# A change to a kernel

A Trainium2 kernel in raw Bass. Each change is traced through the code before it is run; then its result is given, and at the end why.

## The inputs

From the reference program:

~~~python
kernel_name = 'mk_gnn_resnorm_d1_gnn_r8_40db97'
~~~

The reference program's inputs, by name, type and shape:

~~~text
x: float32 [6250, 128]
src: int32 [100000]
dst: int32 [100000]
edge_type_8: int32 [100000]
node_type_8: int32 [6250]
L0_gnn_w_comp_k: float32 [8, 4]
L0_gnn_w_basis_k: float32 [4, 16384]
L0_gnn_w_comp_q: float32 [8, 4]
L0_gnn_w_basis_q: float32 [4, 16384]
L0_gnn_w_comp_v: float32 [8, 4]
L0_gnn_w_basis_v: float32 [4, 16384]
L0_gnn_w_comp_a: float32 [8, 4]
L0_gnn_w_basis_a: float32 [4, 16384]
L0_gnn_relation_pri: float32 [8, 8]
L0_gnn_relation_att: float32 [8, 8, 16, 16]
L0_gnn_relation_msg: float32 [8, 8, 16, 16]
L0_gnn_loop_weight: float32 [128, 128]
L0_gnn_bias: float32 [128]
~~~

## The kernel

This version passes the check below. Parts that the changes do not touch are left out, as marked.

~~~python
import concourse.bass as bass
from concourse import mybir
from contextlib import ExitStack
def graph_transformer_layer(
    nc: bass.Bass,
    x: bass.AP,
    src: bass.AP,
    dst: bass.AP,
    edge_type: bass.AP,
    node_type: bass.AP,
    comp_k: bass.AP,
    basis_k: bass.AP,
# ... lines 13 to 22 left out
    bias: bass.AP,
    out: bass.AP,
):
    f32, i32, bf16 = mybir.dt.float32, mybir.dt.int32, mybir.dt.bfloat16
    ALU, ACT, AX = mybir.AluOpType, mybir.ActivationFunctionType, mybir.AxisListType
    P = 128
    N, D = x.shape
    E = src.shape[0]
    T, H, DK, _ = rel_att.shape
    NB = comp_k.shape[1]
# ... lines 33 to 35 left out
    BLOCKS = -(-N // P)
    NP = BLOCKS * P
    CB = 7
    CHUNKS = BLOCKS // CB
    CN = CB * P
    HALF = CN // 2
    assert CHUNKS * CB == BLOCKS and CN % 2 == 0 and HALF <= 512
    G = 32
    NBATCH = G // 4
    IL = 16
    IH = G // IL
    TROWS = 112
    TPR = 7
    TILES = TROWS * TPR
# ... lines 50 to 53 left out
    GROUPS = -(-(TILES + BLOCKS - 1) // G)
    IPR = 7
    ITEMS = P * IPR
    assert GROUPS * G <= ITEMS and GROUPS % 2 == 0
    W = D + H
# ... lines 59 to 62 left out
    WORK = 4 * P + 2 * 4 * P + 2 * 4 * D + WR * 4 * W + 2 * IH * P + 3 * IH * P
# ... lines 64 to 70 left out
    with ctx:
# ... lines 72 to 75 left out
        def sem(name):
            return ctx.enter_context(nc.semaphore(name))
# ... lines 78 to 88 left out
        agg = sb("agg", [P, BLOCKS * W])
# ... lines 90 to 96 left out
        kv = sb("kv", [P, 2 * G * 2 * D])
        onehot = sb("onehot", [P, 2 * G * P])
        work = sb("work", [P, WORK])
        seg = sb("seg", [P, 2 * (IH * P + 1)])
        rows8 = sb("rows8", [1, 3 * H * G])
        end_run = sb("end_run", [1, 2 * H * G + 2])
        end_out = sb("end_out", [1, 2 * H * G])
# ... lines 104 to 106 left out
        idx_now = [sb(f"idx_now{r}", [P, G], i32) for r in range(2)]
# ... lines 108 to 110 left out
            def take(self, n, rows=P):
                self.at += n
                assert self.at <= self.size
                return self.tensor[0:rows, self.at - n:self.at]
# ... lines 115 to 118 left out
        wv = s2.take(WR * 4 * W).rearrange("p (r u w) -> p r u w", r=WR, u=4)
# ... lines 120 to 123 left out
        s1 = Space(kv, 2 * G * 2 * D)
# ... lines 125 to 140 left out
        h1 = Space(onehot, 2 * G * P)
# ... lines 142 to 149 left out
        fc = h1.take(IPR * 6).rearrange("p (k c) -> p k c", k=6)
        ic = h1.take(IPR * 3).bitcast(i32).rearrange("p (k c) -> p k c", k=3)
        pad_rows = h1.take(3 * P, PADT).bitcast(i32)
        coef_q = Space(onehot, 2 * G * P, at=2 * G * P - BLOCKS * NB).take(BLOCKS * NB)
        assert h1.at <= 2 * G * P - BLOCKS * NB
        a0 = Space(agg, BLOCKS * W)
        rows3 = a0.take(TPR * 3 * P)
        pairs.append(rows3[:, 0:2 * TILES])
        s0i = rows3.bitcast(i32)
        tdst = s0i[0:TROWS, 0:TPR * P].rearrange("p (c e) -> p c e", c=TPR)
        irows = s0i.rearrange("p (c k e) -> p c k e", c=IPR, k=3)
        irow = s0i.rearrange("p (c f) -> p c f", c=IPR)
        lanes = a0.take(IPR * P).rearrange("p (c e) -> p c e", c=IPR)
        krow = a0.take(3 * ITEMS, 1).rearrange("p (k i) -> p k i", k=3)
        etf = tfl[:, 0:IPR * P].rearrange("p (c e) -> p c e", c=IPR)
        srcf = pairs[0][:, 0:IPR * P].rearrange("p (c e) -> p c e", c=IPR)
        biasr = neg_lane[:, :].rearrange("p (c e) -> p c e", c=IPR)
        hq = Space(onehot, 2 * G * P - BLOCKS * NB, at=G * P)
        Bq = hq.take(NB * D)
        x_q = [hq.take(CN) for _ in range(2)]
        xTq = hq.take(CN)
        s3 = Space(kv, 2 * G * 2 * D)
        x3 = [s3.take(CN) for _ in range(2)]
        xT3 = [s3.take(CN) for _ in range(2)]
        y = [s3.take(CN) for _ in range(2)]
        yo = s3.take(CN)
        anT = s3.take(2 * NB * P).rearrange("p (r b n) -> p r b n", r=2, b=NB)
        rden = s3.take(CB * H).rearrange("p (c h) -> p c h", c=CB)
        factor = [s3.take(NB * CB * H).rearrange("p (b c h) -> p b c h", b=NB, c=CB) for _ in range(2)]
# ... lines 179 to 184 stand in the diff
        PB = [pb(f"pb{i}") for i in range(8)]
        s_const = sem("s_const")
        s_bases_loaded = sem("s_bases_loaded")
        s_last_weights_loaded = sem("s_last_weights_loaded")
        s_comp_loaded = sem("s_comp_loaded")
        s_relations_loaded = sem("s_relations_loaded")
        s_setup = sem("s_setup")
        s_tile_rows = sem("s_tile_rows")
        s_tile_dst = sem("s_tile_dst")
        s_tile_blocks_out = sem("s_tile_blocks_out")
        s_tile_blocks_in = sem("s_tile_blocks_in")
        s_scan = sem("s_scan")
        s_chain = sem("s_chain")
        s_pair_made = sem("s_pair_made")
        s_column = sem("s_column")
        s_item_rows = sem("s_item_rows")
        s_item_blocks = sem("s_item_blocks")
        s_item_keys = sem("s_item_keys")
        s_item_starts = sem("s_item_starts")
        s_lanes_rows = sem("s_lanes_rows")
        s_stage0 = sem("s_stage0")
        s_items_turned = sem("s_items_turned")
        s_items_copied = sem("s_items_copied")
        s_x_loaded = [sem(f"s_x_loaded{r}") for r in range(2)]
        s_node_types_loaded = [sem(f"s_node_types_loaded{r}") for r in range(2)]
        s_x_turned = sem("s_x_turned")
        s_xT_copied = sem("s_xT_copied")
        s_types = sem("s_types")
# ... lines 213 to 224 left out
        s_x_again = [sem(f"s_x_again{r}") for r in range(2)]
        s_x_again_turned = sem("s_x_again_turned")
        s_x_again_copied = sem("s_x_again_copied")
        s_q_product = sem("s_q_product")
        s_q_first = sem("s_q_first")
        s_q_terms = sem("s_q_terms")
        s_indices = [sem(f"s_indices{r}") for r in range(2)]
        s_segments = [sem(f"s_segments{r}") for r in range(2)]
        s_gathered = [[sem(f"s_gathered{r}_{b}") for b in range(NBATCH)] for r in range(2)]
        s_squares = sem("s_squares")
        s_one_hot = sem("s_one_hot")
        s_one_hot_turned = sem("s_one_hot_turned")
        s_spread_copied = sem("s_spread_copied")
        s_edge_queries = sem("s_edge_queries")
        s_products = sem("s_products")
        s_scores = sem("s_scores")
        s_scores_turned = sem("s_scores_turned")
        s_ends_turned = sem("s_ends_turned")
        s_carried_turned = sem("s_carried_turned")
        s_tops_turned = sem("s_tops_turned")
        s_rise_placed = sem("s_rise_placed")
        s_carry_terms = sem("s_carry_terms")
        s_maxima = sem("s_maxima")
        s_weights = sem("s_weights")
        s_rise = sem("s_rise")
        s_rescaled = sem("s_rescaled")
        s_weighted = sem("s_weighted")
        s_item_sums = sem("s_item_sums")
# ... lines 253 to 260 stand in the diff
        s_products_copied = sem("s_products_copied")
        s_block_multiplied = sem("s_block_multiplied")
        s_layer_out = sem("s_layer_out")
        s_residual = sem("s_residual")
        s_stats = sem("s_stats")
# ... lines 266 to 271 stand in the diff
        TERMS = 2 * NB
        XU = ((0, 4), (4, CB))
        def slot_uses(slot):
            return len(range(slot, BLOCKS, SLOTS))
        def copied(n):
            return n * RG + (RG if n < BLOCKS - 1 else 2)
        def stage_of(n, g):
            return stage[:, n % SLOTS, :, :].rearrange("p t (k q c) -> p k t q c", k=2, q=RG)[:, :, :, g, :]
        def bank_of(g):
            return PB[4 + g][:, :].rearrange("p (k t c) -> p k t c", k=2, t=T)
        TILES_AT, STARTS_AT, BIAS_AT, QUERIES_AT = 4, 8, 24, BLOCKS - 4
        COLUMNS_AT = [12, 13, 15, 16, 18, 19, 20]
        ITEMS_AT = [34, 35, 37, 38]
        ITEM_TURNS = [(0, 0, 4), (0, 4, IPR), (1, 0, 4), (1, 4, IPR)]
        MX_SCAN, MX_CARRY, MX_TOP, MX_DIFF, MX = 2, 12, 17, 18, 20
        V3 = 3
        XAT = 3
# ... lines 289 to 295 stand in the diff
        QBANK = [4, 5, 6, 7, 0, 1, 3]
        QGROUPS = [(0, 2), (2, 4), (4, CB)]
        mark = {}
        def weights_of(b):
            return PB[1][:, b % 2 * 4 * H:(b % 2 + 1) * 4 * H].rearrange("p (u h) -> p u h", u=4)
        def known(g):
            return isinstance(g, int)
        def after(engine, s, base, per, k):
            if known(base) and base * per + k <= 0:
                return
            engine.wait_ge(s, base * per + k)
        def hold(engine):
            engine.wait_ge(s_const, 8)
        def hold_apart(engine):
            engine.sem_inc(s_hold, 1)
        @block.vector
        def _(dve):
            n = [0]
            def did(ins, name=None):
                n[0] += 1
                ins.then_inc(s_setup, 1)
                if name:
                    mark[name] = n[0]
                dve.wait_ge(s_setup, n[0])
            v = nc.vector
            did(v.memset(comp, 0.0), "comp_zero")
            did(v.memset(att, 0.0))
            did(v.memset(msg, 0.0), "rel_zero")
            for r in range(2):
# ... lines 325 to 341 left out
            def terms(n):
# ... lines 343 to 345 left out
                for b in range(NB):
                    if b % 2 == 0:
                        dve.wait_ge(s_projected, n * 2 + b // 2 + 1)
                    for kind in range(2):
# ... lines 350 to 352 left out
                        if b == 0:
                            v.tensor_scalar(o, of, c, None, ALU.mult).then_inc(s_terms, 1)
                        else:
                            dve.wait_ge(s_terms, n * TERMS + 2 * (b - 1) + kind + 1)
                            v.scalar_tensor_tensor(o, of, c, o, ALU.mult, ALU.add).then_inc(s_terms, 1)
            def scale_relations():
                dve.wait_ge(s_relations_loaded, 16 * 3 * H)
                a3 = att.rearrange("p (t d) -> p t d", t=T)
                did(v.scalar_tensor_tensor(a3, a3, SCALE, pri.unsqueeze(2).broadcast_to([P, T, RW]),
                                           ALU.mult, ALU.mult), "att")
# ... lines 363 to 382 left out
            def items():
# ... lines 384 to 389 left out
                did(v.tensor_scalar(fc[:, 5, :], fc[:, 1, :], float(P), None, ALU.mult), "item_block")
            def bias_terms():
# ... lines 392 to 398 left out
                for k in range(3):
                    did(v.tensor_copy(bias3[32 * k:32 * k + 32, :], bias_p[32 * k:32 * k + 32, k, :]), "bias")
# ... lines 401 to 444 left out
            def combine(ch):
                for c0, c1 in QGROUPS:
                    for b in range(1, NB):
                        for c in range(c0, c1):
                            if b == 1:
                                dve.wait_ge(s_q_first, ch * CB + c + 1)
                            else:
                                dve.wait_ge(s_q_terms, (ch * CB + c0) * (NB - 1) + (b - 2) * (c1 - c0) + c - c0 + 1)
                            o = q_all[:, bass.ds((ch * CB + c) * D, D)]
                            v.scalar_tensor_tensor(o, PB[QBANK[c]][:, b * D:(b + 1) * D],
                                                   coef_q[:, bass.ds((ch * CB + c) * NB + b, 1)], o,
                                                   ALU.mult, ALU.add).then_inc(s_q_terms, 1)
            combine(0)
            with dve.Fori(1, CHUNKS) as ch:
                combine(ch)
            def rows_of(par, b):
                o = (par * G + b * 4) * 2 * D
                return kv[:, o:o + 4 * 2 * D].rearrange("p (u f) -> p u f", u=4)
            def products(g, par, use, b):
                dve.wait_ge(s_gathered[par][b], use * 64 + 64)
                dve.wait_ge(s_edge_queries, g * NBATCH + b + 1)
                v.tensor_tensor(prod[:, b % 2, :, :], rows_of(par, b)[:, :, 0:D],
                                PB[2 + b % 2][:, :].rearrange("p (u d) -> p u d", u=4), ALU.mult)\
# ... lines 468 to 478 left out
            HG = H * G
# ... lines 480 to 484 left out
            def maxima(g, par, use):
# ... lines 486 to 502 left out
                def carried():
# ... lines 504 to 507 left out
                    step(v.memset(r8[:, 2, :, G - 1:G], -BIG))
# ... lines 509 to 538 left out
                def differences():
# ... lines 540 to 544 left out
                    v.tensor_copy(run_out, ahead[:, G - 1::G])
                    step(v.tensor_scalar(delta, delta, carries[0:1, bass.ds(g * G, 1)], None, ALU.mult))
                    assert k[0] == MX
                return scans, carried, tops, differences
            def weigh(g, par, b):
# ... lines 550 to 552 left out
                v.tensor_tensor(w[:, :, 0:D].rearrange("p u (h k) -> p u h k", h=H),
                                rows.rearrange("p u (h k) -> p u h k", h=H),
                                weights_of(b).unsqueeze(3).broadcast_to([P, 4, H, DK]), ALU.mult)\
                    .then_inc(s_weighted, 1)
            def blocks_of(g, i, count):
                return nc.values_load_multi_w_load_instructions(
                    iblk[0:1, bass.ds(g * G + i, count)], engines=(dve.engine,), min_val=0,
                    max_val=BLOCKS - 1, skip_runtime_bounds_check_because="clamped when written")[1]
            def rescale(g):
                (blk,) = blocks_of(g, 0, 1)
                a = agg[:, bass.ds(blk * W, W)]
                dve.wait_ge(s_rise, g + 1)
                after(dve, s_added, g, G, 0)
                v.tensor_tensor(a[:, 0:D].rearrange("p (h k) -> p h k", h=H),
                                a[:, 0:D].rearrange("p (h k) -> p h k", h=H),
                                rise[:, :].unsqueeze(2).broadcast_to([P, H, DK]), ALU.mult)\
                    .then_inc(s_rescaled, 1)
                v.tensor_tensor(a[:, D:W], a[:, D:W], rise[:, :], ALU.mult).then_inc(s_rescaled, 1)
                dve.wait_ge(s_rescaled, g * 2 + 2)
            def adding(g, halves, banks=SBANKS):
# ... lines 573 to 576 left out
                def add(i):
                    if i % 2 == 0:
                        dve.wait_ge(s_item_sums, g * 2 * NBATCH + i // 2 + 1)
                    after(dve, s_added, g, G, i)
                    a = agg[:, bass.ds(blks[i - first] * W, W)]
                    v.tensor_tensor(a, a, PB[banks[i // 2 % len(banks)]][:, (i % 2) * 256:(i % 2) * 256 + W],
                                    ALU.add).then_inc(s_added, 1)
# ... lines 584 to 626 left out
                            extra[1]()
                            merge(adds, [my_scores])
                        else:
                            merge(adds, [mine] + extra + [my_scores])
            dve.wait_ge(s_stage0, STAGE0)
            group(0, 0, 0, 0)
            group(1, 1, 0, 1)
            with dve.Fori(1, GROUPS // 2) as it:
                group(it * 2, 0, it, 2)
                group(it * 2 + 1, 1, it, 2)
            g = GROUPS - 1
            late = adding(g - 1, ADDS[0] + ADDS[1])
            for k, steps in enumerate(maxima(g, 1, GROUPS // 2 - 1)):
                late[2 * k]()
                late[2 * k + 1]()
                steps()
            late[8]()
            late[9]()
            weigh(g, 1, 0)
            rescale(g)
            weigh(g, 1, 1)
            for b in range(NBATCH):
                merge(adding(g, range(2 * b, 2 * b + 2), LAST_SBANKS), [lambda: weigh(g, 1, b + 2)] if b + 2 < NBATCH else [])
            dve.wait_ge(s_added, GROUPS * G)
            v.memset(eps, EPS)
            def chained(ins, s, base, k):
                ins.then_inc(s, 1)
                dve.wait_ge(s, base + k)
            def products3(ch, par):
# ... lines 656 to 672 stand in the diff
                    dve.wait_ge(s_layer_out, ch * 2 + h + 1)
                    v.scalar_tensor_tensor(y[par][:, c0 * D:c1 * D], PB[4 + 2 * par + h][:, 0:(c1 - c0) * D],
                                           0.0, x3[par][:, c0 * D:c1 * D], ALU.max, ALU.add)\
                        .then_inc(s_residual, 1)
                    dve.wait_ge(s_residual, ch * 2 + h + 1)
                    for c in range(c0, c1):
                        v.bn_stats(stats[:, c, :], y[par][:, c * D:(c + 1) * D]).then_inc(s_stats, 1)
                dve.wait_ge(s_stats, ch * CB + CB)
                after(dve, s_normalised, ch, CB, 0)
# ... lines 682 to 693 stand in the diff
            def stage3(ch, par, first=False, final=False):
                if not final:
                    products3(ch + 1, 1 - par)
                if not first:
                    normalise(ch - 1, 1 - par)
                residual(ch, par)
            products3(0, 0)
            stage3(0, 0, first=True)
            stage3(1, 1)
            with dve.Fori(1, CHUNKS // 2) as it:
# ... lines 704 to 710 stand in the diff
                after(sp, s_x_turned, ch - 1, 2, 0)
                rest = N - (CHUNKS - 1) * CN - (CB - 1) * P if ch == CHUNKS - 1 else P
                xi = x_in[ch % 2].rearrange("p (c d) -> p c d", c=CB)
                sp.dma_start(xi[:, 0:CB - 1, :],
                             x[ch * CN:ch * CN + (CB - 1) * P, :].rearrange("(c p) d -> p c d", p=P))\
                    .then_inc(s_x_loaded[ch % 2], 16)
                sp.dma_start(xi[0:rest, CB - 1, :], x[ch * CN + (CB - 1) * P:ch * CN + (CB - 1) * P + rest, :])\
                    .then_inc(s_x_loaded[ch % 2], 16)
            def types_chunk(ch):
                if ch < 2:
                    sp.wait_ge(s_setup, mark[f"types_zero{ch}"])
                after(sp, s_types, ch - 1, 1, 0)
                many = N - (CHUNKS - 1) * CN if ch == CHUNKS - 1 else CN
                for k in range(3):
                    sp.dma_start(ntype[ch % 2][32 * k:32 * k + T, 0:many],
                                 node_type[ch * CN:ch * CN + many].rearrange("(a n) -> a n", a=1)
                                 .broadcast_to([T, many])).then_inc(s_node_types_loaded[ch % 2], 16)
            x_chunk(0)
            sp.wait_ge(s_setup, mark["comp_zero"])
            for k in range(3):
                for j, w in ((2, comp_a), (3, comp_q)):
                    sp.dma_start(comp[32 * k:32 * k + T, j * NB:(j + 1) * NB], w).then_inc(s_comp_loaded, 16)
            types_chunk(0)
            for kind, w in enumerate((basis_k, basis_v)):
                sp.dma_start(Bkv[:, :, kind, :], w.rearrange("b (i o) -> i b o", o=D)).then_inc(s_bases_loaded, 16)
            sp.wait_ge(s_setup, mark["rel_zero"])
            for h in range(H):
                r = slice(h * DK, (h + 1) * DK)
                c = h * DK % RW
                sp.dma_start(msg.rearrange("p (t d) -> p t d", t=T)[r, :, c:c + DK],
# ... lines 741 to 743 left out
            def x_again(ch, par):
                after(sp, s_x_again_turned, ch - 1, CB, 0)
                hold(sp)
                rest = N - (CHUNKS - 1) * CN - (CB - 1) * P if known(ch) and ch == CHUNKS - 1 else P
                xi = x_q[par].rearrange("p (c d) -> p c d", c=CB)
                sp.dma_start(xi[:, 0:CB - 1, :],
                             x[bass.ds(ch * CN, (CB - 1) * P), :].rearrange("(c p) d -> p c d", p=P))\
                    .then_inc(s_x_again[par], 16)
                sp.dma_start(xi[0:rest, CB - 1, :], x[bass.ds(ch * CN + (CB - 1) * P, rest), :])\
                    .then_inc(s_x_again[par], 16)
            def indices(g, par):
                after(sp, s_scores, g - 2, NBATCH, NBATCH)
                hold(sp)
                sp.dma_start(idx_now[par][:, :], rows_idx[:, bass.ds(g * G, G)]).then_inc(s_indices[par], 16)
            def segments(g, par):
# ... lines 759 to 762 left out
                for i in range(IH):
                    sp.dma_start(seg3[:, i, :], item_bias[bass.ds(g * G + i * IL, IL), :]
                                 .rearrange("(a l) e -> a l e", a=1).broadcast_to([H, IL, P]))\
# ... lines 766 to 790 left out
            with sp.Fori(1, CHUNKS // 2) as it:
                x_again(it * 2, 0)
                x_again(it * 2 + 1, 1)
            x_again(CHUNKS - 1, 0)
            with sp.Fori(1, GROUPS // 2) as it:
                indices(it * 2, 0)
                segments(it * 2, 0)
                indices(it * 2 + 1, 1)
                segments(it * 2 + 1, 1)
            sp.wait_ge(s_weighted, (GROUPS - 1) * NBATCH)
            whole = BLOCKS - 1
            rest = N - whole * P
            def load(ch, par):
                after(sp, s_residual, ch - 1, 2, 0)
                hold(sp)
                last = known(ch) and ch == CHUNKS - 1
                n = CB - 1 if last else CB
                xc = x3[par].rearrange("p (c d) -> p c d", c=CB)
                sp.dma_start(xc[:, 0:n, :],
                             x[bass.ds(ch * CN, n * P), :].rearrange("(c p) d -> p c d", p=P))\
# ... lines 811 to 813 left out
            def store(ch):
                sp.wait_ge(s_normalised, ch * CB + CB)
                hold(sp)
                last = known(ch) and ch == CHUNKS - 1
                n = CB - 1 if last else CB
                oc = yo.rearrange("p (c d) -> p c d", c=CB)
                sp.dma_start(out[bass.ds(ch * CN, n * P), :].rearrange("(c p) d -> p c d", p=P),
                             oc[:, 0:n, :]).then_inc(s_stored, 16)
                if last:
                    sp.dma_start(out[whole * P:N, :], oc[0:rest, n, :]).then_inc(s_stored, 16)
# ... lines 824 to 826 left out
            with sp.Fori(0, CHUNKS // 2 - 1) as it:
                load(it * 2 + 2, 0)
                store(it * 2)
                load(it * 2 + 3, 1)
                store(it * 2 + 1)
# ... lines 832 to 834 left out
            sp.wait_ge(s_stored, 16 * (CHUNKS + 1))
        @block.gpsimd
        def _(pool):
# ... lines 838 to 874 left out
            for k in range(3):
                pool.dma_start(bias_in[32 * k:32 * k + 1, :], bias.rearrange("(a d) -> a d", a=1))\
# ... lines 877 to 881 left out
            pool.dma_start(tfl, tile_blocks.rearrange("(a k) t -> a (k t)", a=1).broadcast_to([P, 2 * TILES]))\
# ... lines 883 to 889 left out
            for k in range(IPR):
# ... lines 891 to 894 left out
                g_.tensor_tensor(pair[:, TILES:2 * TILES], pair[:, 0:TILES], tgap, ALU.mult)\
# ... lines 896 to 914 left out
            did(g_.tensor_scalar(biasr, biasr, 0.0, -BIG, ALU.is_gt, ALU.mult))
            pool.dma_start(item_bias.rearrange("(p c) e -> p c e", c=IPR), biasr).then_inc(s_item_starts, 16)
            for k in range(IPR):
                did(g_.tensor_scalar(lanes[:, k, :], lanes[:, k, :], -1.0, fc[:, 5, k:k + 1],
                                     ALU.mult, ALU.add))
            did(g_.tensor_copy(srcf, irows[:, :, 1, :]))
            did(g_.tensor_copy(etf, irows[:, :, 2, :]))
            did(g_.tensor_scalar(srcf, srcf, float(T), None, ALU.mult))
# ... lines 923 to 933 left out
            did(g_.tensor_tensor(carries[:, 1:], carries[:, 1:], it_[:, 1:], ALU.mult))
            did(g_.tensor_tensor(it_, if_, il_, ALU.subtract))
            did(g_.tensor_scalar(it_, it_, 0.0, None, ALU.is_equal))
            did(g_.tensor_tensor(if_, it_, carries[:, :], ALU.mult))
            did(g_.memset(il_[:, last:], 0.0))
            did(g_.tensor_tensor(il_[:, 0:last], it_[:, 0:last], carries[:, 1:], ALU.mult))
            for k, a in enumerate((if_, carries[:, :], il_)):
                did(g_.tensor_scalar(car[:, k, :], a, -1.0, BIG, ALU.add, ALU.mult))
            g_.memset(end_run[:, :], 0.0).then_inc(s_stage0, 1)
            g_.memset(run_top[:, :], 0.0).then_inc(s_stage0, 1)
            for r in range(2):
                g_.memset(seg[:, (r + 1) * (IH * P + 1) - 1:(r + 1) * (IH * P + 1)], -BIG)\
                    .then_inc(s_stage0, 1)
            pool.wait_ge(s_items_turned, 2 * IPR)
            g_.memset(agg[:, :], 0.0).then_inc(s_stage0, 1)
            for r in range(SLOTS):
                pool.wait_ge(s_table_stored[r], 16 * slot_uses(r))
            def gather(g, par, use):
                after(pool, s_indices[par], use, 16, 16)
                for b in range(NBATCH):
                    after(pool, s_weighted, g - 2, NBATCH, b + 1)
                    hold_apart(pool)
                    for u in range(4):
                        i = b * 4 + u
                        o = (par * G + i) * 2 * D
                        pool.indirect_dma_start(
                            out=kv[:, o:o + 2 * D], out_offset=None, in_=table,
                            in_offset=bass.IndirectOffsetOnAxis(ap=idx_now[par][:, i:i + 1], axis=0))\
                            .then_inc(s_gathered[par][b], 16)
            gather(0, 0, 0)
            gather(1, 1, 0)
# ... lines 965 to 986 stand in the diff
            act.wait_ge(s_setup, mark["comp_zero"])
            for k in range(3):
                for j, w in enumerate((comp_k, comp_v)):
                    act.dma_start(comp[32 * k:32 * k + T, j * NB:(j + 1) * NB], w).then_inc(s_comp_loaded, 16)
            act.wait_ge(s_setup, mark["rel_zero"])
            for h in range(H):
                r = slice(h * DK, (h + 1) * DK)
                c = h * DK % RW
                act.dma_start(att.rearrange("p (t d) -> p t d", t=T)[r, :, c:c + DK],
                              rel_att[:, h, :, :].rearrange("t i j -> i t j")).then_inc(s_relations_loaded, 16)
                with nc.allow_non_contiguous_dma(reason="64 priorities"):
                    act.dma_start(pri[r, :], rel_pri[:, h:h + 1].rearrange("t a -> a t").broadcast_to([DK, T]))\
                        .then_inc(s_relations_loaded, 16)
            def copy_x(ch, u):
                c0, c1 = XU[u]
                act.wait_ge(s_x_turned, ch * 2 + u + 1)
                after(act, s_projected, (ch - 1) * CB + c1, 2, 0)
                a_.activation(xT[:, c0 * P:c1 * P], PB[0][:, 0:(c1 - c0) * P], ACT.Copy).then_inc(s_xT_copied, 1)
            def copy_coefs(ch):
                act.wait_ge(s_coef_product, ch + 1)
                each = (PB[7] if ch == 0 else PB[0])[:, 0:CB * 4 * NB].rearrange("p (c j) -> p c j", c=CB)
                for o, j0, j1 in ((coef_kv, 0, 2 * NB), (ca, 2 * NB, 3 * NB), (coef_q, 3 * NB, 4 * NB)):
                    w = (j1 - j0) * CB
                    cp = a_.activation(o[:, ch * w:(ch + 1) * w].rearrange("p (c j) -> p c j", c=CB),
                                       each[:, :, j0:j1], ACT.Copy)
                cp.then_inc(s_coef_copied, 1)
            def copy_kvT(n):
                act.wait_ge(s_kv_turned, n + 1)
                after(act, s_table_product, n - 1, RG, 0)
                a_.activation(kvT[:, n % 2, :, :].rearrange("p k n -> p (k n)"), PB[1][:, 0:2 * P], ACT.Copy)\
                    .then_inc(s_kvT_copied, 1)
            def copy_table(n, g):
                act.wait_ge(s_table_product, n * RG + g + 1)
                after(act, s_table_stored[n % SLOTS], n // SLOTS, 16, 0)
                a_.activation(stage_of(n, g), bank_of(g), ACT.Copy).then_inc(s_table_copied, 1)
# ... lines 1022 to 1038 left out
            def copy_again(ch, u):
                c0, c1 = 4 * u, min(4 * u + 4, CB)
                act.wait_ge(s_x_again_turned, ch * CB + c1)
                after(act, s_q_product, ch - 1, CB, c1)
                a_.activation(xTq[:, c0 * P:c1 * P], PB[2][:, 0:(c1 - c0) * P], ACT.Copy)\
                    .then_inc(s_x_again_copied, 1)
            def query_first(ch, final=False):
                for c in range(CB):
                    act.wait_ge(s_q_product, ch * CB + c + 1)
                    hold(act)
                    a_.activation(q_all[:, bass.ds((ch * CB + c) * D, D)], PB[QBANK[c]][:, 0:D], ACT.Copy,
                                  scale=coef_q[:, bass.ds((ch * CB + c) * NB, 1)]).then_inc(s_q_first, 1)
                    if not final and c in (3, CB - 1):
                        copy_again(ch + 1, c // 4)
            def first_hot(b):
                after(act, s_one_hot, b, 1, 0)
                hold(act)
                for u in range(4):
                    square = a_.activation(sq[:, u, :], lane[:, :], ACT.Square,
                                           bias=neg_lane[:, bass.ds(b * 4 + u, 1)])
# ... lines 1059 to 1061 left out
                a_.activation(onehot[:, bass.ds(b * (4 * P), 4 * P)], sq[:, :, :].rearrange("p u e -> p (u e)"),
                              ACT.Relu, bias=1.0, scale=-1.0).then_inc(s_one_hot, 1)
# ... lines 1064 to 1072 left out
            with act.Fori(1, CHUNKS - 1) as ch:
# ... lines 1074 to 1078 left out
            def one_hot(g, par, b):
                after(act, s_one_hot, g, NBATCH, b)
                hold(act)
                for u in range(4):
                    square = a_.activation(sq[:, u, :], lane[:, :], ACT.Square,
                                           bias=neg_lane[:, bass.ds(g * G + b * 4 + u, 1)])
# ... lines 1085 to 1087 left out
                o = (par * G + b * 4) * P
                a_.activation(onehot[:, o:o + 4 * P], sq[:, :, :].rearrange("p u e -> p (u e)"), ACT.Relu,
                              bias=1.0, scale=-1.0).then_inc(s_one_hot, 1)
            def evacuate(g, b):
                act.wait_ge(s_one_hot_turned, g * NBATCH + b + 1)
                after(act, s_edge_queries, g, NBATCH, b - 1)
                a_.activation(spread[:, b % 2, :, :].rearrange("p u e -> p (u e)"), PB[0][:, :], ACT.Copy)\
                    .then_inc(s_spread_copied, 1)
            def carry_terms(g):
                after(act, s_maxima, g - 1, MX, MX_CARRY)
                hold(act)
                for k in range(3):
                    a_.activation(rows8[:, k * H * G:(k + 1) * H * G].rearrange("p (h i) -> p h i", h=H),
                                  car[:, k, bass.ds(g * G, G)].unsqueeze(1).broadcast_to([1, H, G]),
                                  ACT.Copy).then_inc(s_carry_terms, 1)
            def exponentials(g, b):
# ... lines 1104 to 1113 left out
                a_.activation(weights_of(b), d, ACT.Exp)
                a_.activation(wv[:, b % WR, :, D:W], d, ACT.Exp).then_inc(s_weights, 1)
            def rise_exp(g):
                act.wait_ge(s_rise_placed, g + 1)
                after(act, s_rescaled, g, 2, 0)
                a_.activation(rise[:, :], PB[7][:, 8:8 + H], ACT.Exp).then_inc(s_rise, 1)
            def group(g, par, prev, final=False):
                for s in range(NBATCH):
# ... lines 1122 to 1127 left out
                    elif prev:
                        for b in WEIGHS[s]:
                            exponentials(g - 1, b)
                    if s + 2 < NBATCH:
                        evacuate(g, s + 2)
                    elif not final:
                        evacuate(g + 1, s + 2 - NBATCH)
                    if s + 3 < NBATCH:
                        if not (known(g) and g == 0):
                            one_hot(g, par, s + 3)
                    elif not final:
                        one_hot(g + 1, 1 - par, s + 3 - NBATCH)
            act.wait_ge(s_q_terms, BLOCKS * (NB - 1))
            for b in range(2):
                evacuate(0, b)
            group(0, 0, False)
            group(1, 1, True)
            with act.Fori(1, GROUPS // 2 - 1) as it:
                group(it * 2, 0, True)
                group(it * 2 + 1, 1, True)
            group(GROUPS - 2, 0, True)
            group(GROUPS - 1, 1, True, final=True)
            carry_terms(GROUPS - 1)
            def copy_x3(ch, par):
                for u, (c0, c1) in enumerate(((0, 4), (4, CB))):
                    act.wait_ge(s_x3_turned, ch * CB + c1)
                    after(act, s_layer_out, ch - 1, 2, 0)
                    a_.activation(xT3[par][:, c0 * P:c1 * P], PB[2 + u][:, 0:(c1 - c0) * P], ACT.Copy)\
                        .then_inc(s_xT3_copied, 1)
            exponentials(GROUPS - 1, 0)
            exponentials(GROUPS - 1, 1)
            rise_exp(GROUPS - 1)
            copy_x3(0, 0)
            for b in range(2, NBATCH):
                exponentials(GROUPS - 1, b)
            def copy_products(ch, par, c):
                act.wait_ge(s_products_turned, ch * CB + c + 1)
                after(act, s_block_multiplied, ch, CB, c - 1)
                k = (par * CB + c) % 2
                a_.activation(anT[:, k, :, :].rearrange("p b n -> p (b n)"), PB[k][:, :], ACT.Copy)\
                    .then_inc(s_products_copied, 1)
            def deviation(ch):
                act.wait_ge(s_mean_var, ch * CB + CB)
                a_.activation(rstd, mv[:, :, 1], ACT.Sqrt, bias=eps[:, 0:1]).then_inc(s_deviation, 1)
            def stage3(ch, par, first=False, final=False):
                for c in range(1, CB):
                    copy_products(ch, par, c)
                    if c == 3 and not first:
                        deviation(ch - 1)
                    if c == XAT + 1 and not final:
                        copy_x3(ch + 1, 1 - par)
                if not final:
                    copy_products(ch + 1, 1 - par, 0)
            copy_products(0, 0, 0)
            stage3(0, 0, first=True)
            stage3(1, 1)
            with act.Fori(1, CHUNKS // 2) as it:
                stage3(it * 2, 0)
# ... lines 1186 to 1191 stand in the diff
            def turn_x(ch, u):
                if u == 0:
                    pe.wait_ge(s_x_loaded[ch % 2], ch // 2 * 32 + 32)
                bank_free()
                c0, c1 = XU[u]
                for c in range(c0, c1):
                    mm = t_.transpose(PB[0][:, (c - c0) * P:(c - c0 + 1) * P], x_in[ch % 2][:, c * D:(c + 1) * D],
                                      ident[:, :])
                mm.then_inc(s_x_turned, 1)
                bank0.append((s_xT_copied, ch * 2 + u + 1))
            def coefficients(ch):
                pe.wait_ge(s_types, ch + 1)
                if ch > 0:
                    bank_free()
                bank = PB[7] if ch == 0 else PB[0]
                for c in range(CB):
                    mm = t_.matmul(bank[:, c * 4 * NB:(c + 1) * 4 * NB], is_type[ch % 2][:, c * P:(c + 1) * P],
                                   comp_s, start=True, stop=True)
                mm.then_inc(s_coef_product, 1)
                if ch > 0:
                    bank0.append((s_coef_copied, ch + 1))
            def turn_items(i):
                a, k0, k1 = ITEM_TURNS[i]
                if i == 0:
                    pe.wait_ge(s_lanes_rows, 1)
                bank_free()
                for k in range(k0, k1):
                    t_.transpose(PB[0][:, (k - k0) * P:(k - k0 + 1) * P], (lanes, srcf)[a][:, k, :],
                                 ident[:, :]).then_inc(s_items_turned, 1)
# ... lines 1221 to 1283 left out
            def query_products(ch, par, use_next=None):
                for c in range(CB):
                    if c % 4 == 0:
                        pe.wait_ge(s_x_again_copied, ch * 2 + c // 4 + 1)
                    done = min(c1 for _, c1 in QGROUPS if c1 > c)
# ... lines 1289 to 1302 left out
            with pe.Fori(1, CHUNKS // 2) as it:
                query_products(it * 2, 0, it)
                query_products(it * 2 + 1, 1, it + 1)
# ... lines 1306 to 1309 left out
            HG = H * G
            def turn(g, par, b):
                pe.wait_ge(s_one_hot, g * NBATCH + b + 1)
                after(pe, s_spread_copied, g, NBATCH, b)
                for u in range(4):
                    o = (par * G + b * 4 + u) * P
                    mm = t_.transpose(PB[0][:, u * P:(u + 1) * P], onehot[:, o:o + P], ident[:, :])
                mm.then_inc(s_one_hot_turned, 1)
            def queries(g, b):
                blks = nc.values_load_multi_w_load_instructions(
                    iblk[0:1, bass.ds(g * G + b * 4, 4)], engines=(pe.engine,), min_val=0,
# ... lines 1321 to 1323 left out
                for u in range(4):
                    mm = t_.matmul(PB[2 + b % 2][:, u * D:(u + 1) * D], spread[:, b % 2, u, :],
                                   q_all[:, bass.ds(blks[u] * D, D)], start=True, stop=True)
# ... lines 1327 to 1355 left out
            def place_rise(g, par):
                pe.wait_ge(s_maxima, g * MX + MX)
                t_.matmul(PB[7][:, 8:8 + H], onehot[0:1, par * G * P:par * G * P + P],
                          run_top[:, 2 * H:3 * H], start=True, stop=True).then_inc(s_rise_placed, 1)
            def sums(g, par, k, banks=SBANKS):
                b, h = k // 2, k % 2
                pe.wait_ge(s_weighted, g * NBATCH + b + 1)
                after(pe, s_added, g, G, min(2 * (k - len(banks)) + 2, 2 * (k - 2) + 2))
                for u in range(2):
                    o = (par * G + 2 * k + u) * P
                    mm = t_.matmul(PB[banks[k % len(banks)]][:, u * 256:u * 256 + W], onehot[:, o:o + P],
# ... lines 1367 to 1396 left out
                        turn_tops(gp)
                    for k in halves[1:]:
                        sums(*whose, k)
            turn(0, 0, 0)
            turn(0, 0, 1)
            queries(0, 0)
            def turn_x3(ch, par, use):
                last = known(ch) and ch == CHUNKS - 1
                pe.wait_ge(s_x3_loaded[par], (use + (2 if last else 1)) * 16)
                after(pe, s_xT3_copied, ch, 2, 0)
                for c in range(CB):
                    t_.transpose(PB[2 + c // 4][:, c % 4 * P:(c % 4 + 1) * P],
                                 x3[par][:, c * D:(c + 1) * D], ident[:, :]).then_inc(s_x3_turned, 1)
            group(0, 0, 0)
            group(1, 1, 1)
            with pe.Fori(1, GROUPS // 2 - 1) as it:
                group(it * 2, 0, 2)
                group(it * 2 + 1, 1, 2)
            group(GROUPS - 2, 0, 2)
            group(GROUPS - 1, 1, 2, final=True)
            g = GROUPS - 1
            turn_scores(g, 1)
            sums(g - 1, 0, 12)
            turn_ends(g)
            sums(g - 1, 0, 13)
            turn_carried(g)
            sums(g - 1, 0, 14)
            turn_tops(g)
# ... lines 1425 to 1437 stand in the diff
                                      anb[par][:, b, c * D:(c + 1) * D], ident[:, :])
                mm.then_inc(s_products_turned, 1)
            def stage3(ch, par, use_next=None):
                for c in range(CB):
                    if c + 1 < CB:
                        turn_products(ch, par, c + 1)
                    elif use_next is not None:
                        turn_products(ch + 1, 1 - par, 0)
                    if c % 4 == 0:
                        pe.wait_ge(s_xT3_copied, ch * 2 + c // 4 + 1)
                        after(pe, s_residual, ch - 1, 2, 0)
                    pe.wait_ge(s_products_copied, ch * CB + c + 1)
                    o = PB[4 + 2 * par + c // 4][:, c % 4 * D:(c % 4 + 1) * D]
                    for b in range(NB):
                        mm = t_.matmul(o, anT[:, (par * CB + c) % 2, b, :], Ba[:, b, :],
                                       start=(b == 0), stop=False)
                    mm.then_inc(s_block_multiplied, 1)
                    t_.matmul(o, xT3[par][:, c * P:(c + 1) * P], Wl[:, :], start=False, stop=False)
                    mm = t_.matmul(o, ones3, bias3, start=False, stop=True)
                    if c in (3, CB - 1):
                        mm.then_inc(s_layer_out, 1)
                    if c == XAT and use_next is not None:
                        turn_x3(ch + 1, 1 - par, use_next)
            turn_products(0, 0, 0)
            pe.wait_ge(s_last_weights_loaded, 16 * 5)
            pe.wait_ge(s_setup, mark["bias"])
            stage3(0, 0, 0)
            stage3(1, 1, 1)
            with pe.Fori(1, CHUNKS // 2 - 1) as it:
                stage3(it * 2, 0, it)
                stage3(it * 2 + 1, 1, it + 1)
# ... lines 1469 to 1492 left out
~~~

## The check

Each version is built for the chip and then run in the instruction-level simulator with its race detector on. The run must end, and the outputs must be finite and agree with the reference within bounds. A version can fail by a data race, a semaphore race, a deadlock, NaN or inf, wrong values, a read of memory that it has not written, or a refusal by the build. The simulator fills memory that was never written with NaN and refuses most reads of bytes that still belong to an earlier tile.

## Change 1, to the kernel above

~~~diff
--- before.py
+++ after.py
@@ -179,6 +179,7 @@
         stats = s3.take(CB * 6).rearrange("p (c k) -> p c k", c=CB)
         mv = s3.take(CB * 2).rearrange("p (c k) -> p c k", c=CB)
         rstd = s3.take(CB)
+        shift = s3.take(CB)
         eps = s3.take(1)
         h3 = Space(onehot, 2 * G * P)
         anb = [h3.take(NB * CN).rearrange("p (b n) -> p b n", b=NB) for _ in range(2)]
@@ -253,8 +254,7 @@
         s_added = sem("s_added")
         s_x3_loaded = [sem(f"s_x3_loaded{r}") for r in range(2)]
         s_factors = sem("s_factors")
-        s_products_dve = sem("s_products_dve")
-        s_products_pool = sem("s_products_pool")
+        s_products_made = sem("s_products_made")
         s_x3_turned = sem("s_x3_turned")
         s_xT3_copied = sem("s_xT3_copied")
         s_products_turned = sem("s_products_turned")
@@ -266,6 +266,7 @@
         s_mean_var = sem("s_mean_var")
         s_deviation = sem("s_deviation")
         s_inverse_deviation = sem("s_inverse_deviation")
+        s_shift = sem("s_shift")
         s_normalised = sem("s_normalised")
         s_stored = sem("s_stored")
         block = ctx.enter_context(nc.Block())
@@ -289,7 +290,9 @@
         SUMS = [[12, 13], [14, 15]] + [[2 * k, 2 * k + 1] for k in range(6)]
         ADDS = [[11, 12], [13, 14, 15], [0]] + [[2 * k - 1, 2 * k] for k in range(1, 6)]
         SBANKS = [4, 5]
-        LAST_SBANKS = [4, 5, 0]
+        LAST_SBANKS = [4, 5, 0, 2, 3]
+        FIRST_PART = 3
+        SPLIT = 4
         WEIGHS = [[], [], [0, 1], [2], [3], [4], [5, 6], [7]]
         wave_of = {b: (w[0], w[-1]) for w in WEIGHS for b in w}
         STAGE0 = 5
@@ -656,17 +659,18 @@
                 ag = agg[:, bass.ds(ch * (CB * W), CB * W)].rearrange("p (c w) -> p c w", c=CB)
                 chained(v.tensor_scalar(rden, ag[:, :, D:W], 1e-30, None, ALU.max), s_factors, ch * V3, 1)
                 chained(v.reciprocal(rden, rden), s_factors, ch * V3, 2)
-                after(dve, s_products_pool, ch - 1, 2, 0)
                 cab = ca[:, bass.ds(ch * (CB * NB), CB * NB)].rearrange("p (c b) -> p b c", b=NB)
                 chained(v.tensor_tensor(factor[par], rden.unsqueeze(1).broadcast_to([P, NB, CB, H]),
                                         cab.unsqueeze(3).broadcast_to([P, NB, CB, H]), ALU.mult),
                         s_factors, ch * V3, V3)
                 after(dve, s_products_turned, ch - 1, CB, 0)
-                for b in range(2):
-                    v.tensor_tensor(anb[par][:, b, :].rearrange("p (c h k) -> p c h k", c=CB, h=H),
-                                    ag[:, :, 0:D].rearrange("p c (h k) -> p c h k", h=H),
-                                    factor[par][:, b].unsqueeze(3).broadcast_to([P, CB, H, DK]),
-                                    ALU.mult).then_inc(s_products_dve, 1)
+                for c0, c1 in ((0, FIRST_PART), (FIRST_PART, CB)) if known(ch) and ch == 0 else ((0, CB),):
+                    for b in range(NB):
+                        pr = v.tensor_tensor(anb[par][:, b, c0 * D:c1 * D].rearrange("p (c h k) -> p c h k", c=c1 - c0, h=H),
+                                             ag[:, c0:c1, 0:D].rearrange("p c (h k) -> p c h k", h=H),
+                                             factor[par][:, b, c0:c1].unsqueeze(3).broadcast_to([P, c1 - c0, H, DK]),
+                                             ALU.mult)
+                    pr.then_inc(s_products_made, 1)
             def residual(ch, par):
                 after(dve, s_normalised, ch - 1, CB, 0)
                 for h, (c0, c1) in enumerate(((0, 4), (4, CB))):
@@ -682,12 +686,14 @@
                 hold_apart(dve)
                 for c in range(CB):
                     v.bn_aggr(mv[:, c, :], stats[:, c, :]).then_inc(s_mean_var, 1)
-            def normalise(ch, par):
+            def normalise(ch, par, cs=range(CB)):
                 dve.wait_ge(s_deviation, ch + 1)
                 v.reciprocal(rstd, rstd).then_inc(s_inverse_deviation, 1)
                 dve.wait_ge(s_inverse_deviation, ch + 1)
+                if len(cs) < CB:
+                    v.scalar_tensor_tensor(shift, mv[:, :, 0], -1.0, rstd, ALU.mult, ALU.mult).then_inc(s_shift, 1)
                 after(dve, s_stored, ch, 16, 0)
-                for c in range(CB):
+                for c in cs:
                     v.tensor_scalar(yo[:, c * D:(c + 1) * D], y[par][:, c * D:(c + 1) * D],
                                     mv[:, c, 0:1], rstd[:, c:c + 1], ALU.subtract, ALU.mult)\
                         .then_inc(s_normalised, 1)
@@ -704,7 +710,7 @@
                 stage3(it * 2, 0)
                 stage3(it * 2 + 1, 1)
             stage3(CHUNKS - 1, 0, final=True)
-            normalise(CHUNKS - 1, 0)
+            normalise(CHUNKS - 1, 0, range(SPLIT))
         @block.sync
         def _(sp):
             def x_chunk(ch):
@@ -965,22 +971,6 @@
             with pool.Fori(1, GROUPS // 2) as it:
                 gather(it * 2, 0, it)
                 gather(it * 2 + 1, 1, it)
-            def products3(ch, par):
-                pool.wait_ge(s_factors, ch * V3 + V3)
-                after(pool, s_products_turned, ch - 1, CB, 0)
-                hold_apart(pool)
-                ag = agg[:, bass.ds(ch * (CB * W), CB * W)].rearrange("p (c w) -> p c w", c=CB)
-                for b in range(2, NB):
-                    g_.tensor_tensor(anb[par][:, b, :].rearrange("p (c h k) -> p c h k", c=CB, h=H),
-                                     ag[:, :, 0:D].rearrange("p c (h k) -> p c h k", h=H),
-                                     factor[par][:, b].unsqueeze(3).broadcast_to([P, CB, H, DK]),
-                                     ALU.mult).then_inc(s_products_pool, 1)
-            products3(0, 0)
-            products3(1, 1)
-            with pool.Fori(1, CHUNKS // 2) as it:
-                products3(it * 2, 0)
-                products3(it * 2 + 1, 1)
-            products3(CHUNKS - 1, 0)
         @block.scalar
         def _(act):
             a_ = nc.scalar
@@ -1186,6 +1176,11 @@
                 stage3(it * 2 + 1, 1)
             stage3(CHUNKS - 1, 0, final=True)
             deviation(CHUNKS - 1)
+            act.wait_ge(s_shift, 1)
+            act.wait_ge(s_stored, (CHUNKS - 1) * 16)
+            for c in range(SPLIT, CB):
+                a_.activation(yo[:, c * D:(c + 1) * D], y[0][:, c * D:(c + 1) * D], ACT.Identity,
+                              bias=shift[:, c:c + 1], scale=rstd[:, c:c + 1]).then_inc(s_normalised, 1)
         @block.tensor
         def _(pe):
             t_ = nc.tensor
@@ -1425,13 +1420,15 @@
             sums(g - 1, 0, 15)
             place_rise(g, 1)
             pe.wait_ge(s_products, GROUPS * NBATCH)
-            turn_x3(0, 0, 0)
             for k in range(2 * NBATCH):
                 sums(g, 1, k, LAST_SBANKS)
+            pe.wait_ge(s_added, GROUPS * G)
+            turn_x3(0, 0, 0)
             def turn_products(ch, par, c):
                 if c == 0:
-                    pe.wait_ge(s_products_dve, ch * 2 + 2)
-                    pe.wait_ge(s_products_pool, ch * 2 + 2)
+                    pe.wait_ge(s_products_made, 1 if known(ch) and ch == 0 else ch + 2)
+                if known(ch) and ch == 0 and c == FIRST_PART:
+                    pe.wait_ge(s_products_made, 2)
                 after(pe, s_products_copied, ch, CB, c - 1)
                 for b in range(NB):
                     mm = t_.transpose(PB[(par * CB + c) % 2][:, b * P:(b + 1) * P],
~~~

### Trace

1. The diff, hunk by hunk.
 - `shift = s3.take(CB)`: 7 more fp32 per partition in the `kv` overlay; `eps` moves up by 7.
 - `s_products_dve` and `s_products_pool` become `s_products_made`; `s_shift` is new.
 - `LAST_SBANKS` goes from `[4, 5, 0]` to `[4, 5, 0, 2, 3]`; `FIRST_PART = 3` and `SPLIT = 4` are added.
 - DVE `products3` makes all NB products, in two parts for chunk 0; the pool wait goes.
 - `normalise` gains `cs` and the `shift` computation.
 - The last `normalise` covers columns 0..3 only.
 - Pool `products3` and its calls go.
 - ACT finishes columns 4..6 of the last chunk into `yo`, adding to `s_normalised`.
 - PE: `turn_x3(0, 0, 0)` moves from before the last group's sums to after them and after `pe.wait_ge(s_added, GROUPS * G)`; `turn_products` waits on `s_products_made`.

2. Space. `kv` holds 2·32·2·D = 16384 words with D = 128. The seven CN buffers take 7·896 = 6272, and `anT` takes 2·NB·128, with NB·128 filling at most a 512-word bank, so at most 1024. The remaining fields are small, and 7 more words fit. `eps` is written by `v.memset(eps, EPS)` at its new place under the same name. Closed.

3. Product counts. Does every chunk's wait match? Chunk 0 increments `s_products_made` twice, to 1 (columns 0..2) and 2 (columns 3..6). Chunk 1 brings it to 3, and chunk n to n+2. PE waits 1 for chunk 0 at c = 0, 2 at c = `FIRST_PART` = 3, and `ch + 2` otherwise. The increment sits on the last of NB in-order DVE instructions. In shapes, `c1 - c0` is 3 then 4 and the slices `c0 * D:c1 * D` agree. The counts close.

4. Reuse of `anb` and `factor`. DVE waits `s_products_turned` ≥ (ch−1)·CB before writing `anb[par]`, so chunk ch−2, which used the same half, has been read. `factor[par]` is now read only by DVE, whose own chained `s_factors` waits stand between those reads and its next write two chunks later. With the Pool readers gone, the removed wait has nothing left to guard. No remaining printed wait names either old semaphore.

5. Final normalise. Who writes `shift` before ACT reads it? DVE waits `s_inverse_deviation`, then issues `v.scalar_tensor_tensor(shift, mv[:, :, 0], -1.0, rstd, ...)` with `s_shift` attached, giving −mean·rstd in [P, 7]. ACT waits `s_shift` ≥ 1. The instruction is issued only where `len(cs) < CB`, once, in the last chunk. `scale * y + bias` equals (y − mean)·rstd. `y[0]` was complete before `bn_stats`, through `s_residual`, which DVE had waited on. Per-partition bias and scale are legal ACT operands.

6. `yo` and `s_normalised`. ACT waits `s_stored` ≥ (CHUNKS−1)·16, and the earlier chunks store with one DMA each, so the old `yo` has left. Can two incrementing engines meet an intermediate wait? Both begin only after the previous store has landed, so SP's previous wait has passed. The remaining wait is the full count CHUNKS·CB, which needs all 4 + 3 increments. Closed.

7. Banks in the last group. `sums(g, 1, k, LAST_SBANKS)` waits `s_added` ≥ g·G + 2(k−5) + 2. For k = 0 that is g·G − 8, yet bank 4 was last read by items 28 and 29 of group g−1. Is anything else holding PE? It also waits `s_weighted` ≥ g·NBATCH + 1, from `weigh(g, 1, 0)`, which DVE issues after `late[8]()` and `late[9]()`. The Trainium skill's TensorE page gives VectorE a strict FIFO queue, so those reads precede that completion; this also covers bank 5 at k = 1. For k = 5, bank 4 again, the wait is g·G + 2, items 0 and 1 added. Banks 2 and 3 at k = 3 and 4 held queries, whose readers finish under `pe.wait_ge(s_products, GROUPS * NBATCH)`. DVE's `adding(g, ..., LAST_SBANKS)` uses the same list. No bank fault appears.

8. The moved `turn_x3`. It writes banks 2 and 3, which the sums now use, so it must follow their adds, and the new wait on `s_added` does that. Who waits on its result? ACT's `copy_x3(0, 0)` does, with `act.wait_ge(s_x3_turned, ch * CB + c1)`, that is ≥ 4. Only `turn_x3` increments `s_x3_turned` in the printed code.

9. Where does `copy_x3(0, 0)` stand on ACT? The unchanged order is:
 - `exponentials(GROUPS - 1, 0)` and `exponentials(GROUPS - 1, 1)`
 - `rise_exp(GROUPS - 1)`
 - `copy_x3(0, 0)`
 - `for b in range(2, NBATCH): exponentials(GROUPS - 1, b)`
 The exponentials of batches 2..7 therefore cannot issue until `s_x3_turned` reaches 4.

10. Does PE need those batches before `turn_x3`? It runs `sums(g, 1, k, ...)` for k = 0..15. With b = k // 2, k = 0..3 need `s_weighted` of g·8+1 and g·8+2, which batches 0 and 1 supply. At k = 4, b = 2, PE waits `s_weighted` ≥ g·8+3. The increment comes from `weigh(g, 1, 2)`, which reads `weights_of(2)`, written by `exponentials(g, 2)` with `s_weights`. The head of `weigh` is left out. Its wait on `s_weights` is not shown, but `s_weights` is raised exactly when those weights are complete, and `weigh` has no other printed order after the Exp.

11. The cycle is as follows.
 - ACT is at `copy_x3(0, 0)`, waiting on PE's `turn_x3`.
 - PE is at `sums` k = 4, waiting on DVE's `weigh` of batch 2.
 - DVE waits on ACT's `exponentials(g, 2)`, which is behind `copy_x3`.
 Before the change `turn_x3(0, 0, 0)` preceded the sums, so ACT was released at once. Could ACT have done batch 2 earlier? The final `group` handles `exponentials(g - 1, b)` only, and the printed loop from 2 is the sole source for the last group. In addition `s_added` ≥ GROUPS·G needs all 32 items of the last group, which depend on the same batches.

12. Weighing. The product counts, the shared `s_normalised` and the bank rotation hold. The three-engine cycle depends on program order rather than timing, so it occurs on every schedule, and it comes before any stage 3 result. The only part not seen is the wait at the head of `weigh`. Without it the passing kernel would have nothing ordering its reads of batch 2's weights. The forecast is a deadlock in the last group, with ACT at `copy_x3(0, 0)` and PE at the fifth sum.

Verdict before the run: it deadlocks (chance of passing: 3 in 100).

### Result

The version deadlocked.

~~~text
DeadlockException: Deadlock detected!
simulate(): machine quiescent with 8 timeline(s) still parked — deadlock:
  Core 0: PE waits for DVE, DVE waits for ACT, ACT waits for PE.
  The program has branches, so an instruction said to be still to come may never run.
  Core 0: PE is stuck at I-11907 (EventSemaphore, just before kernel.py:1361): s_weighted (Sem188) is 202 and must be >= 203. DVE I-3245 (TensorTensor, kernel.py:556) would add 1, but DVE is stuck at it; 5 more instructions would add to it.
  Core 0: DVE is stuck at I-3245 (TensorTensor, kernel.py:556): s_weights (Sem185) is 202 and must be >= 203. ACT I-7389 (Activation, kernel.py:1105) would add 1, but comes 5 instructions after I-7381, where ACT is stuck; 5 more instructions would add to it.
  Core 0: ACT is stuck at I-7381 (Activation, kernel.py:1145): s_x3_turned (Sem195) is 0 and must be >= 4. PE I-11956 (Matmult, kernel.py:1403) would add 1, but comes 37 instructions after I-11907, where PE is stuck; 48 more instructions would add to it.
  Core 0: PL is stuck at I-12658 (EventSemaphore): barrier_Pool_Activation_PE_DVE_SP_gather (Sem96) is 0 and must be >= 4. PE I-12651 (Drain, just after kernel.py:1453) would add 1, but comes 609 instructions after I-11907, where PE is stuck; 3 more instructions would add to it.
  Core 0: SP is stuck at I-4235 (EventSemaphore, just before kernel.py:815): s_residual (Sem201) is 0 and must be >= 2. DVE I-3609 (TensorScalarPtr, kernel.py
~~~

## Trying a fix

Step 11 found this cycle. PE needs `s_weighted` 203 (it is 202), DVE needs `s_weights` 203 (202), and ACT needs `s_x3_turned` 4 (0) at `copy_x3(0, 0)`. The moved `turn_x3(0, 0, 0)` set it off. That copy must follow batches 2..7, keeping the turn after the bank reads.

~~~diff
--- before.py
+++ after.py
@@ -1148,7 +1148,7 @@
             exponentials(GROUPS - 1, 1)
             rise_exp(GROUPS - 1)
-            copy_x3(0, 0)
             for b in range(2, NBATCH):
                 exponentials(GROUPS - 1, b)
+            copy_x3(0, 0)
             def copy_products(ch, par, c):
                 act.wait_ge(s_products_turned, ch * CB + c + 1)
~~~

ACT now issues every exponential of the last group before waiting for `turn_x3`, so `weigh`, `sums` and the adds can run to `GROUPS * G`. The copy still precedes `copy_products(0, 0, 0)`, matching PE's order. No count or space total changes. Left to chance is a fault first reached in stage 3, in the merged products or the split last normalise; the trace closed those counts, so a pass is likely. Chance of passing: 90 in 100.

The patched version passed the check.

The pass confirms that the cycle is gone and that the simulator finds no further fault behind it; the patched version was not run on a chip. The patch cures the fault by reordering ACT alone and adds no wait. It keeps the whole change, and gives up no overlap that the change still allowed, since `turn_x3(0, 0, 0)` already follows every add of the last group.

## Why change 1 failed

The deciding rule comes from the code and the message: each engine stays at an unmet wait, and every supplier lies behind another such wait. Before the change `turn_x3(0, 0, 0)` came ahead of the last group's sums, so ACT's early `copy_x3(0, 0)` was freed without them. A chip would hang too (not run): the architecture page of the Trainium skill gives each engine its own instruction stream, synchronized through semaphores, and no timing breaks the cycle.

The trace in hindsight. Steps 9 to 11 decided it, and they hold. Step 10 rested on the left-out head of `weigh`; the message settles it by showing DVE waiting for `s_weights`. The pass of the patched version supports, in the simulator only, the closings on product counts, the `yo` split and the bank rotation.

To carry over. When a producer is moved later on one engine, find each consumer's place in its own engine's program, and check whether work queued behind that consumer feeds the waits that now precede the producer.
